# A change to a kernel

A Trainium2 kernel in raw Bass. Each change is traced through the code before it is run; then its result is given, and at the end why.

## The inputs

The reference program's inputs, by name, type and shape:

~~~text
x: float32 [6250, 256]
src: int32 [200000]
dst: int32 [200000]
L0_gnn_W: float32 [4, 256, 64]
L0_gnn_a_src: float32 [4, 64]
L0_gnn_a_dst: float32 [4, 64]
L0_mix_Wqkv: float32 [256, 768]
L0_mix_Wout: float32 [256, 256]
L0_mix_gamma: float32 [256]
L0_ffn_W_gat: float32 [256, 16]
L0_ffn_att_src: float32 [4, 4]
L0_ffn_att_dst: float32 [4, 4]
L0_ffn_b_gat: float32 [16]
L0_ffn_ln_gamma: float32 [16]
L0_ffn_ln_beta: float32 [16]
L0_ffn_W1: float32 [4, 256, 512]
L0_ffn_b1: float32 [4, 512]
L0_ffn_W2: float32 [4, 512, 256]
L0_ffn_b2: float32 [4, 256]
L0_ffn_edge_index: int32 [2, 131072]
~~~

## The kernel

This version passes the check below. Parts that the changes do not touch are left out, as marked.

~~~python
from contextlib import ExitStack, contextmanager
import concourse.bass as bass
from concourse import mybir
ALU = mybir.AluOpType
ACT = mybir.ActivationFunctionType
AX = mybir.AxisListType
F32 = mybir.dt.float32
I32 = mybir.dt.int32
BF16 = mybir.dt.bfloat16
P = 128
N = 6250
D = 256
H = 4
TILES = -(-N // P)
NPAD = TILES * P
LAST = N - (TILES - 1) * P
HIS = -(-NPAD // 256)
E1 = 200000
E2 = 131072
OFF_WINDOW = 16000.0
UNIT = 4
ROW = 1176
UNITS = ROW // UNIT
BLOCK = 256
WIDE = E2 // P + BLOCK
# ... lines 26 to 33 stand in the diff
FREE_LOTS = 6
LOT = 8
BIG = 1.0e38
EPS = 1e-5
FIRST_UNITS = 184
PLACED_WITH_NODES = 48
# ... lines 40 to 45 stand in the diff
ROWS = H * (BUNDLE + 1)
LINE = ROWS + 1
def stand_apart(engine, sem):
# ... lines 49 to 55 left out
        self.slope = slope
        self.width = width // H
        self.row = width + H
# ... lines 59 to 65 stand in the diff
    def __init__(self, engine, sem, start=0):
        self.engine, self.sem, self.n = engine, sem, start
    def __call__(self, ins):
# ... lines 69 to 71 left out
class Network:
    def __init__(self, dve, link):
        self.dve, self.link = dve, link
# ... lines 75 to 83 left out
    def clean(self, a, b, gap):
        def halves(ap):
            v = ap.rearrange("p (n q k) -> p n q k", q=2, k=gap)
            return v[:, :, 0, :], v[:, :, 1, :]
        self.exchange(*halves(b), *halves(a))
    def sort(self, a, b, smallest, largest):
        size = smallest
        while size <= largest:
            self.fold(a, b, size)
            a, b = b, a
            yield
            gap = size // 4
            while gap:
                self.clean(a, b, gap)
                a, b = b, a
                gap //= 2
                yield
            size *= 2
# ... lines 102 to 104 left out
def stage(nc):
    with ExitStack() as s:
        held = []
        def sem(name):
            held.append(s.enter_context(nc.semaphore(name)))
            return held[-1]
        yield sem
# ... lines 112 to 116 left out
def build_program(nc, x, src, dst, gw, gas, gad, wqkv, wout, gamma, wgat, fas, fad, bgat, lng, lnb,
# ... lines 118 to 120 left out
    with ExitStack() as ctx:
# ... lines 122 to 148 left out
        summed, kept = ctx.enter_context(ExitStack()), ctx.enter_context(ExitStack())
        key_max = kept.enter_context(nc.sbuf_tensor("in_k_max", [P, D], F32))
        tables = StepTables(nc, kept, gnn)
        behind = (kept.enter_context(nc.sbuf_tensor("edges_sorted_behind", [P, STREAM_UNITS * UNIT], F32)),
                  kept.enter_context(nc.sbuf_tensor("edges_unit_place_behind", [P, STREAM_UNITS], I32)))
        with stage(nc) as sem:
            constants(nc, c, sem)
        with ExitStack() as shared:
            window_hot = shared.enter_context(nc.sbuf_tensor("gnn_window_onehot", [P, gnn.grid], F32))
            rows = SortedRows(nc, shared)
            with stage(nc) as sem:
                scatter = UnitScatter(c, d, rows, behind)
                nodes_and_keys(nc, c, sem, d, x, gw, gas, gad, wqkv, src, dst, edges, rows, window_ends, key_max, gnn, ffn, tables,
# ... lines 162 to 164 left out
        with stage(nc) as sem:
            acc = stream(nc, summed, c, sem, d, gnn, tables, x, wqkv, wout, gamma, key_max, scatter)
# ... lines 167 to 180 left out
class Consts:
    def __init__(self, nc, ctx):
        def sb(name, shape, dt=F32):
            return ctx.enter_context(nc.sbuf_tensor(name, shape, dt))
        self.row_i = sb("iota_row_i", [P, P], I32)
        self.col_i = sb("iota_col_i", [P, 1], I32)
        self.row = sb("iota_row", [P, P])
        self.lo = sb("iota_lo", [P, 2])
        self.ident = sb("identity", [P, P])
        self.ones = sb("ones", [P, P])
        self.before = sb("before", [P, P])
# ... lines 192 to 201 left out
def constants(nc, c, sem):
    made_iota, cs = sem("made_iota"), sem("const_step")
    with nc.sbuf_tensor("shifted_row", [P, P], I32) as shr, nc.sbuf_tensor("shifted_col", [P, 1], I32) as shc, \
# ... lines 205 to 207 left out
        def _(pool):
            pool.iota(c.row_i[:], [[1, P]], 0, 0).then_inc(made_iota, 1)
            pool.iota(c.col_i[:], [[0, 1]], 0, 1).then_inc(made_iota, 1)
# ... lines 211 to 228 left out
def transposes(nc, pe, act, jobs, ps, given, taken, ident):
    banks = ps.shape[1]
    if pe is not None:
        for j, (ins, _, _) in enumerate(jobs):
            if j >= banks:
                pe.wait_ge(taken, j - banks + 1)
            for q, a in enumerate(ins):
                w = a.free_size()
                last = pe.transpose(ps[0:w, j % banks, q * P:(q + 1) * P], a, ident)
            last.then_inc(given, 1)
    if act is not None:
        for j, (_, o, view) in enumerate(jobs):
            act.wait_ge(given, j + 1)
            act.copy(o, view(ps[:, j % banks, :])).then_inc(taken, 1)
def nodes_and_keys(nc, c, sem, d, x, gw, gas, gad, wqkv, src, dst, edges, rows, window_ends, KM, gnn, ffn, tables, window_hot,
                   scatter):
    GT = 7
# ... lines 246 to 248 left out
    T = E2 // P
# ... lines 250 to 252 left out
    loaded, step, measured, rooted, ahead = (sem("in_" + n) for n in ("weights_in", "step", "measured", "rooted", "xn_ready"))
    turned, copied, projected, taken_z, taken_k = (sem("in_" + n) for n in ("turned", "copied", "projected", "z_taken", "k_taken"))
    stored = [sem("z_stored%d" % k) for k in range(RING)]
# ... lines 256 to 262 stand in the diff
        X = sb("in_x", [P, 2, GT, D])
        XT = sb("in_xn_transposed", [P, RING, 2, P])
        WZ = sb("in_w_graph", [P, 2, D + 2 * H])
# ... lines 266 to 271 left out
        i1 = sb("gnn_edges_i", [R1, 2, T1], I32)
        p1 = sb("gnn_edges_p", [R1, T1, 2])
        pad = sb("pad_pairs", [P, P, 2])
        fill = sb("fill_keys", [P, ffn.grid])
        PAIR = sb("edges_pairs_i", [P, 2, T], I32)
        WI = sb("edges_bits", [P, T], I32)
        WF = sb("edges_window", [P, T])
        KEY = sb("edges_keys", [P, WIDE])
        TWO = sb("edges_two", [P, T])
        FILL = sb("edges_fill", [P, TILES], I32)
# ... lines 282 to 287 stand in the diff
        UC = sb("edges_units", [P, TILES])
        UNTIL = sb("edges_units_until", [P, TILES])
        CHUNKS = sb("edges_chunks", [P, TILES])
        OFF = sb("edges_unit_offset", [P, TILES])
        UI = sb("edges_unit_id_i", [P, UNITS], I32)
        UB = sb("edges_unit_bits", [P, UNITS], I32)
# ... lines 294 to 300 left out
        pe_tables = s.enter_context(nc.psum_tensor("tables_ps", [P, 512], F32))
        ps = s.enter_context(nc.psum_tensor("edges_ps", [P, 512], F32))
        making = StepMaking(nc, s, c, sem, d, gnn, tables, window_hot, pe_tables)
# ... lines 304 to 316 stand in the diff
            link(dve.tensor_scalar(LEFT[:].bitcast(I32), two_i[:, 0:TILES], 30, None, ALU.logical_shift_right))
            link(dve.tensor_scalar(CI[:], LEFT[:].bitcast(I32), 8, None, ALU.logical_shift_left))
            link(dve.tensor_tensor(CI[:], CI[:], LEFT[:].bitcast(I32), ALU.subtract))
            link(dve.tensor_scalar(CI[:], CI[:], 13, None, ALU.logical_shift_left))
            link(dve.tensor_tensor(FILL[:], FILL[:], CI[:], ALU.bitwise_or))
            yield
            dve.wait_ge(keys_in, 32)
# ... lines 324 to 327 left out
            yield
            link(dve.tensor_scalar(key_i[:, 0:T], WI[:], 21, None, ALU.logical_shift_left))
            link(dve.tensor_scalar(WI[:], PAIR[:, 1, :], P - 1, None, ALU.bitwise_and))
            yield
            link(dve.tensor_scalar(WI[:], WI[:], 13, None, ALU.logical_shift_left))
            link(dve.tensor_tensor(key_i[:, 0:T], key_i[:, 0:T], WI[:], ALU.bitwise_or))
            yield
            link(dve.tensor_scalar(PAIR[:, 0, :], PAIR[:, 0, :], float(N - 1), None, ALU.min))
            link(dve.tensor_tensor(key_i[:, 0:T], key_i[:, 0:T], PAIR[:, 0, :], ALU.bitwise_or))
            yield
            link(dve.tensor_tensor(key_i[:, 0:T], key_i[:, 0:T], two_i[:], ALU.bitwise_or))
            link(dve.scalar_tensor_tensor(KEY[:, 0:T], WF[:], float(TILES), KEY[:, 0:T], ALU.is_lt, ALU.mult))
            yield
            net = Network(dve, link)
            fill = slice(T, WIDE)
# ... lines 343 to 351 stand in the diff
            link(dve.tensor_copy(LEFT[:], CI[:]))
            for q in range(UNIT - 1):
                link(dve.scalar_tensor_tensor(KEY[:, T + q * TILES:T + (q + 1) * TILES], LEFT[:], float(UNIT - 1 - q),
                                              FILL[:].bitcast(F32), ALU.is_lt, ALU.mult))
            link(dve.tensor_tensor(UC[:], CNT[:], LEFT[:], ALU.subtract))
            link(dve.tensor_scalar(UC[:], UC[:], 1.0 / UNIT, None, ALU.mult))
            at["units"] = link.n
# ... lines 359 to 365 stand in the diff
            link(dve.tensor_tensor(a[:, BLOCK:T // 2], b[:, BLOCK:T // 2], a[:, T - BLOCK:T], ALU.max))
            link(dve.tensor_tensor(a[:, T - BLOCK:T], b[:, BLOCK:T // 2], a[:, T - BLOCK:T], ALU.min))
            yield
            net.clean(a, b, BLOCK)
            yield
            a, b = rows.keys[:], KEY[:]
            gap = BLOCK // 2
            while gap:
                net.clean(a, b, gap)
                a, b = b, a
                gap //= 2
                yield
            dve.wait_ge(summed, 1)
            link(dve.tensor_scalar(CHUNKS[:], ps[:, 0:TILES], float(P // UNIT - 1), None, ALU.add))
# ... lines 380 to 396 left out
            dve.wait_ge(iota, 1)
# ... lines 398 to 413 left out
        def _(dve):
            link = Chain(dve, step)
            pairs = Chain(dve, paired)
# ... lines 417 to 421 left out
            keys = sort_keys(dve)
# ... lines 423 to 441 left out
            def take(v):
                dve.wait_ge(projected, v + 1)
                rows = LAST if v == TILES - 1 else P
# ... lines 445 to 449 left out
                dve.tensor_tensor(KM[0:rows, :], KM[0:rows, :], PK[0:rows, v % 2, 0:D], ALU.max).then_inc(taken_k, 1)
            next(keys)
            next(keys)
            dve.wait_ge(loaded, 16 * 5)
# ... lines 454 to 463 left out
            for k in range(2):
                dve.wait_ge(pairs_in[k], 16)
                pairs(dve.tensor_copy(p1[:, :, k], i1[:, k, :]))
            for g in range(GROUPS):
                for q in range(GT):
                    if g + 1 < GROUPS:
# ... lines 470 to 473 left out
                        if q >= 3:
                            for a in range((q - 3) * 2, min((q - 2) * 2, GT)):
# ... lines 476 to 481 stand in the diff
                        next(steps)
                    take(g * GT + q)
            for _ in keys:
# ... lines 485 to 487 left out
        def _(sp):
            def load(g):
# ... lines 490 to 494 left out
                else:
                    full = TILES - 1
                    sp.dma_start(X[:, g % 2, 0:GT - 1], x[g * GT * P:full * P, :].rearrange("(w i) d -> i w d", i=P)
                                 ).then_inc(x_in[g % 2], 16)
                    sp.dma_start(X[0:LAST, g % 2, GT - 1, :], x[full * P:N, :]).then_inc(x_in[g % 2], 16)
            load(0)
            for k in range(2):
                sp.dma_start(WZ[:, k, 0:D].rearrange("i (h d) -> i h d", h=H),
                             gw[:, k * P:(k + 1) * P, :].rearrange("h i d -> i h d")).then_inc(loaded, 16)
            sp.dma_start(AS[:, 0, :], gas.rearrange("h d -> (h d)").partition_broadcast(P)).then_inc(loaded, 16)
            sp.dma_start(AS[:, 1, :], gad.rearrange("h d -> (h d)").partition_broadcast(P)).then_inc(loaded, 16)
            sp.dma_start(WK[:], wqkv[:, D:2 * D].rearrange("(k i) d -> i k d", k=2)).then_inc(loaded, 16)
            for k in range(2):
                sp.dma_start(PAIR[:, k, :], edges[k].rearrange("(p t) -> p t", p=P)).then_inc(keys_in, 16)
# ... lines 509 to 511 left out
            sp.wait_ge(paired, 3)
            rest = gnn.grid * P - E1
            n = next(r for r in range(P, 0, -1) if rest % r == 0 and rest // r <= P)
# ... lines 515 to 523 stand in the diff
                sp.wait_ge(copied, v + 1)
                sp.dma_start(tile_rows(d["xt"], v), XT[:, v % RING].rearrange("p k i -> p (k i)")).then_inc(xt_stored[v % RING], 16)
                sp.wait_ge(taken_z, v + 1)
# ... lines 527 to 534 left out
        def _(pool):
            pool.iota(UI[:], [[1, UNITS]], 0, 0).then_inc(iota, 1)
            making.gpsimd(pool)
            pool.wait_ge(pairs_stored, 48)
            while scatter.done < PLACED_WITH_NODES:
                part = (scatter.done + LOT - 1) * PLACE_PARTS // UNITS
                pool.wait_ge(sorting, at["places", part])
                scatter.share(pool, LOT)
        @block.tensor
        def _(pe):
# ... lines 545 to 564 left out
                last.then_inc(projected, 1)
            pe.wait_ge(step, at["weights"])
            turn(0)
# ... lines 568 to 573 stand in the diff
                    pe.matmul(ps[:, P:P + TILES], c.before[:], UC[:], start=True, stop=True).then_inc(summed, 1)
                making.tensor(pe, v)
                if v + 2 < TILES:
                    turn(v + 2)
        @block.scalar
        def _(act):
# ... lines 580 to 596 left out
            def count_over(w):
                act.wait_ge(sorting, at["window_of_edges"])
                if w >= 2:
                    act.wait_ge(counted, w - 1)
                act.activation(SIDE[:, w % 2, :], WF[:], ACT.Sign, bias=HALF[:, w:w + 1], accum_out=OVER[:, w:w + 1]
                               ).then_inc(counted, 1)
# ... lines 603 to 615 left out
class StepTables:
    def __init__(self, nc, kept, g):
        def keep(name, shape, dt=F32):
            return kept.enter_context(nc.sbuf_tensor(g.tag + name, shape, dt))
        self.dst = keep("_local_dst", [P, g.grid])
        self.src = keep("_src", [P, g.grid], I32)
# ... lines 622 to 629 stand in the diff
        self.loaded, self.step, self.given, self.made = (sem(t + n) for n in ("_rows_loaded", "_table_step", "_table_pe", "_step_iota"))
        self.line_stored, self.line_in, self.ends_stored, self.ends_in = (
            sem(t + n) for n in ("_line_stored", "_line_in", "_ends_stored", "_ends_in"))
# ... lines 633 to 636 left out
        S, NB = BUNDLE, BUNDLES
        def sb(name, shape, dt=F32):
            return s.enter_context(nc.sbuf_tensor(t + name, shape, dt))
# ... lines 640 to 652 left out
        self.past = sb("_past", [P, B, TILES])
# ... lines 654 to 659 left out
        self.before = sb("_end_before", [1, 1])
# ... lines 661 to 674 left out
        self.at = {}
    def vector(self, dve):
        c, g, B, at, ps = self.c, self.g, self.B, self.at, self.ps
        S, NB = BUNDLE, BUNDLES
        R, cmp1, sums, win, AB, cnt, inc, off, doff = (self.R, self.cmp1, self.sums, self.win, self.AB, self.cnt, self.inc, self.off,
                                                       self.doff)
        sid, past, pastd, wstep, cstep, SR, RES, BE, LK, WT = (self.sid, self.past, self.pastd, self.wstep, self.cstep, self.SR, self.RES,
                                                               self.BE, self.LK, self.WT)
        first, last = self.ends[:, 0:B], self.ends[:, B:2 * B]
        link = Chain(dve, self.step)
# ... lines 685 to 691 left out
        dve.wait_ge(self.loaded, 16)
# ... lines 693 to 753 left out
        for k in range(2):
            link(dve.tensor_scalar(WT[:, k, 1:LINE].rearrange("n (h u) -> n h u", h=H)[:, :, 0:S],
                                   bcast(LK[:, k, :].unsqueeze(1), [NB, H, S]), 1.0, BIG, ALU.subtract, ALU.mult))
        at["line_resets"] = link.n
        link(dve.tensor_tensor(LK[:, 0, 0:1], BE[:, 0, 0:1], BE[:, 2, 0:1], ALU.is_equal))
        link(dve.tensor_copy(self.W0F[:], self.W0[:]))
        link(dve.tensor_scalar(self.W0F[:], self.W0F[:], -float(P), BE[:, 0, 0:1], ALU.mult, ALU.add))
        link(dve.tensor_scalar(self.FO[:], c.row[0:NB, :], self.W0F[:, 0:1], LK[:, 0, 0:1], ALU.is_equal, ALU.mult))
        at["firsts"] = link.n
        yield
    def sync(self, sp, v, pairs_stored):
        t, d, g, B, at, step, line, edge_line = self.t, self.d, self.g, self.B, self.at, self.step, self.line, self.edge_line
        S, NB = BUNDLE, BUNDLES
        if v == 5:
            sp.wait_ge(pairs_stored, 48)
            sp.dma_start(self.R.rearrange("p b e k -> p b (e k)"),
                         d[t + "_pairs"].rearrange("(b c e) k -> c b (e k)", c=P, e=P)).then_inc(self.loaded, 16)
# ... lines 771 to 806 stand in the diff
            sp.wait_ge(step, at["firsts"])
            sp.dma_start(d[t + "_first_onehot"], self.FO[:]).then_inc(self.marks_stored, 16)
    def stored_all(self, sp):
        sp.wait_ge(self.line_in, 32)
        sp.wait_ge(self.marks_stored, 80)
    def gpsimd(self, pool):
        pool.iota(self.sid_i[:], [[P, self.B]], 0, 1).then_inc(self.made, 1)
# ... lines 814 to 819 left out
    def tensor(self, pe, v):
        c, B, ps, at = self.c, self.B, self.ps, self.at
        if v == self.VECTOR_AT[1] + 1:
            pe.wait_ge(self.step, at["sums"])
            pe.matmul(ps[:, 2 * P:2 * P + 2 * (TILES + 1)], c.ones[:], self.sums[:].rearrange("p k w -> p (k w)"),
                      start=True, stop=True).then_inc(self.given, 1)
        if v == self.VECTOR_AT[2] + 1:
            pe.wait_ge(self.step, at["wstep"])
            pe.transpose(ps[0:B, 0:P], self.wstep[:], c.ident[:]).then_inc(self.given, 1)
# ... lines 829 to 845 stand in the diff
class LookUp:
    def __init__(self, nc, s, c, sem, d, g, e, window_hot, places=None):
# ... lines 848 to 855 left out
        def sb(name, shape, dt=F32):
            return s.enter_context(nc.sbuf_tensor(t + name, shape, dt))
# ... lines 858 to 868 left out
    def pairs(self, engine, body):
# ... lines 870 to 885 left out
    def vector(self, dve):
        link = Chain(dve, self.chain)
# ... lines 888 to 902 left out
        def mask(i, n):
# ... lines 904 to 906 left out
            dve.tensor_scalar(self.OHT[:, n].rearrange("p u e -> p (u e)"), self.DR[:, n].rearrange("p u e -> p (u e)"),
                              self.c.lo[:, 0:1], None, ALU.is_equal).then_inc(self.onehot, 1)
# ... lines 909 to 982 left out
class Mix:
    def __init__(self, nc, s, c, sem, d, x, wqkv, wout, gamma, key_max):
        def sb(name, shape, dt=F32):
            return s.enter_context(nc.sbuf_tensor("mix_" + name, shape, dt))
# ... lines 987 to 996 left out
        self.B = sb("v_or_q_turned", [P, 2, D])
# ... lines 998 to 1005 left out
        ps = s.enter_context(nc.psum_tensor("mix_ps", [P, 2, 512], F32))
        self.PA, self.PB = ps[:, 0, :], ps[:, 1, :]
        (self.weights_in, self.step, self.spread, self.kv, self.shifted, self.expd, self.summed, self.kept) = (
            sem("ctx_" + n) for n in ("weights_in", "step", "spread", "kv", "shifted", "exp", "summed", "kept"))
# ... lines 1010 to 1020 left out
    def rows(self, ap, i):
# ... lines 1022 to 1027 left out
    def load(self, sp, half):
        first = self.KEYS // 13
# ... lines 1030 to 1039 left out
        if 0 <= t < TILES:
            if t >= 4:
                sp.wait_ge(self.out, t - 3)
            rows = LAST if t == TILES - 1 else P
            sp.dma_start(self.XR[0:rows, t % 4, :], self.x[t * P:t * P + rows, :]).then_inc(self.x_in[t % 4], 16)
    def store(self, sp, half):
        t = half - self.QUERIES // 13
        if 0 <= t < TILES:
            sp.wait_ge(self.out, t + 1)
            sp.dma_start(self.rows(self.d["xm"], t), self.MO[:, t % 2, :]).then_inc(self.stored[t % 2], 16)
# ... lines 1050 to 1054 left out
    def tensor(self, pe, st):
# ... lines 1056 to 1078 left out
        if t >= 0:
            n, rows = t % 2, LAST if t == TILES - 1 else P
# ... lines 1081 to 1090 left out
            last.then_inc(self.summed, 1)
# ... lines 1092 to 1143 left out
    def vector(self, dve, st):
# ... lines 1145 to 1158 left out
        if t >= 0:
            dve.wait_ge(self.kv, t + 1)
            if t >= 2:
                dve.wait_ge(self.summed, t - 1)
            dve.tensor_tensor(self.A[:, t % 2, :], PA[:, 0:D], self.KB[:], ALU.subtract).then_inc(self.shifted, 1)
            dve.tensor_copy(self.B[:, t % 2, :], PA[:, D:2 * D]).then_inc(self.shifted, 1)
        t = self.at(st, self.KEYS, 12)
        if t >= 0:
            dve.wait_ge(self.summed, t + 1)
# ... lines 1168 to 1221 left out
def stream(nc, kept, c, sem, d, g, e, x, wqkv, wout, gamma, key_max, scatter):
    t = g.tag
    S, NB = BUNDLE, BUNDLES
    F = g.width + 1
    BUF = 4
# ... lines 1227 to 1229 left out
    AT_ONCE = BUNDLES_AT_ONCE
# ... lines 1231 to 1235 left out
    for _ in range(NB):
# ... lines 1237 to 1243 left out
        sem(t + "_" + n) for n in ("rows_cleared", "scores_packed", "scores_turned", "runs_scanned", "line_made", "line_taken",
                                   "line_scanned", "carried", "carry_taken", "scores_shifted"))
    rows_weighed, w_turned, weighed, dipped, faded, link_step, onehot = (
        sem(t + "_" + n) for n in ("rows_weighed", "weights_turned", "weighed", "fade_rows", "faded", "score_step", "onehot"))
    scaled, scaled_too, multiplied, added, rescaled, zeroed, made = (
        sem(t + "_" + n) for n in ("rows_scaled", "rows_scaled_too", "step_summed", "step_added", "sums_rescaled", "sums_zeroed",
                                   "selectors_made"))
    with ExitStack() as s2:
        def sb(name, shape, dt=F32):
            return s2.enter_context(nc.sbuf_tensor(t + name, shape, dt))
# ... lines 1254 to 1261 left out
        X = sb("_run_maximum", [ROWS, GAP + P])
# ... lines 1263 to 1273 left out
        ps = s2.enter_context(nc.psum_tensor(t + "_step_ps", [P, BUF, 512], F32))
# ... lines 1275 to 1288 left out
        def _(sp):
            def load_together(m):
                n, first, past = m % 2, m * AT_ONCE, (m + 1) * AT_ONCE
                if m >= 2:
                    sp.wait_ge(shifted, 2 * AT_ONCE * (m - 1))
                for h in range(H):
                    sp.dma_start(RR[h * (S + 1):h * (S + 1) + S, n],
                                 d[t + "_resets"][first * S:past * S].rearrange("(g u) e -> u g e", u=S)).then_inc(resets_in[n], 16)
# ... lines 1297 to 1428 left out
        def _(dve):
            link = Chain(dve, link_step)
            def hot(piece):
# ... lines 1432 to 1434 left out
                dve.tensor_tensor(OH[:, piece % 2], bcast(e.dst[:, cut].unsqueeze(2), [P, PIECE, P]),
                                  bcast(c.row[:].unsqueeze(1), [P, PIECE, P]), ALU.is_equal).then_inc(onehot, 1)
# ... lines 1437 to 1467 left out
            def shift(j):
# ... lines 1469 to 1476 left out
                dve.tensor_tensor(AR[:, 0:P], p_row, MB[:], ALU.subtract).then_inc(shifted, 1)
# ... lines 1478 to 1496 left out
            def rescale(i, w):
                dve.wait_ge(faded, i + 1)
                dve.wait_ge(added, i * S)
                to = of_window(w).rearrange("p (h f) -> p h f", h=H)
# ... lines 1501 to 1503 left out
            def add(st, w):
# ... lines 1505 to 1507 left out
                to = of_window(w)
                dve.tensor_tensor(to, to, ps[:, st % BUF, 0:g.row], ALU.add).then_inc(added, 1)
# ... lines 1510 to 1515 left out
            dve.tensor_scalar(B4[:], c.row[:, 0:H], float(S + 1), None, ALU.mult).then_inc(made, 1)
            dve.tensor_scalar(SEL[:], c.row[:, 0:2], float(LOW), None, ALU.mult).then_inc(made, 1)
            dve.wait_ge(made, 2)
            dve.tensor_scalar(B4[:], B4[:], c.lo[:, 0:1], None, ALU.is_equal).then_inc(made, 1)
            dve.tensor_scalar(SEL[:], SEL[:], c.lo[:, 0:1], None, ALU.is_equal).then_inc(made, 1)
# ... lines 1521 to 1570 left out
class SortedRows:
    def __init__(self, nc, kept):
        def keep(name, shape, dt=F32):
            return kept.enter_context(nc.sbuf_tensor("edges_" + name, shape, dt))
        self.keys = keep("sorted", [P, WIDE])
        self.unit = keep("unit_place", [P, UNITS], I32)
class UnitScatter:
    def __init__(self, c, d, rows, behind):
        self.keys, self.unit, self.done, self.first = rows.keys, rows.unit, 0, 0
# ... lines 1580 to 1583 left out
        self.late_stored, self.late_loaded = (c.held.enter_context(c.nc.semaphore("late_units_" + n)) for n in ("stored", "loaded"))
# ... lines 1585 to 1605 left out
        self.keys, self.unit, self.first = self.behind_keys, self.behind_unit, FIRST_UNITS
        self.share(pool, STREAM_UNITS)
        self.landed(pool, self.done)
    def keep_late(self, sp):
        late = FIRST_UNITS + STREAM_UNITS
        sp.dma_start(self.behind_keys[:], self.keys[:, FIRST_UNITS * UNIT:late * UNIT]).then_inc(self.late_stored, 16)
        sp.dma_start(self.behind_unit[:], self.unit[:, FIRST_UNITS:late]).then_inc(self.late_stored, 16)
        sp.dma_start(self.late_keys, self.keys[:, late * UNIT:UNITS * UNIT]).then_inc(self.late_stored, 16)
        sp.dma_start(self.late_unit, self.unit[:, late:UNITS]).then_inc(self.late_stored, 16)
        sp.wait_ge(self.late_stored, 64)
    def load_late(self, sp, keys, unit):
        self.keys, self.unit, self.first = keys, unit, FIRST_UNITS + STREAM_UNITS
        sp.dma_start(keys[:], self.late_keys).then_inc(self.late_loaded, 16)
# ... lines 1619 to 1628 left out
        def sb(held, name, shape, dt=F32):
            return held.enter_context(nc.sbuf_tensor(g.tag + name, shape, dt))
# ... lines 1631 to 1637 left out
class ChunkMaking:
    def __init__(self, nc, s, c, sem, d, g, e, window_ends, window_hot, resets):
        t = g.tag
        self.t, self.c, self.d, self.g, self.e, self.ends, self.window_hot = t, c, d, g, e, window_ends, window_hot
        self.B = g.grid // P
        self.loaded, self.step, self.made, self.given, self.turned, self.taken, self.line_stored, self.line_in, self.stored = (
            sem(t + n) for n in (
                "_keys_loaded", "_table_step", "_chunk_iota", "_table_pe", "_cols_turned", "_cols_taken", "_line_stored", "_line_in",
                "_marks_stored"))
        self.rows_stored = sem(t + "_local_rows_stored")
        def sb(name, shape, dt=F32):
            return s.enter_context(nc.sbuf_tensor(t + name, shape, dt))
        B = self.B
# ... lines 1651 to 1657 left out
        self.past = sb("_past", [P, B, TILES])
# ... lines 1659 to 1664 left out
        self.ps = s.enter_context(nc.psum_tensor(t + "_table_ps", [P, 512], F32))
        self.pt = s.enter_context(nc.psum_tensor(t + "_cols_ps", [P, 2, 512], F32))
        self.line = d[t + "_window_line"]
        self.at = {}
    def iota(self, pool):
        pool.iota(self.sid_i[:], [[P, self.B]], 0, 1).then_inc(self.made, 1)
# ... lines 1671 to 1673 left out
        e, g, B, ends, at = self.e, self.g, self.B, self.ends, self.at
        link = self.link = Chain(dve, self.step)
# ... lines 1676 to 1690 left out
    def vector(self, dve):
        e, g, at, link, WX = self.e, self.g, self.at, self.link, self.WX
        KR, SK, SL, RES = self.KR, self.SK, self.SL, self.RES
        dve.wait_ge(self.loaded, 16)
        a, b = KR[:].rearrange("p b e -> p (b e)"), SK[:].rearrange("p b e -> p (b e)")
        passes = 0
        for _ in Network(dve, link).sort(a, b, 2 * UNIT, P):
# ... lines 1698 to 1726 left out
    def load_keys(self, sp):
        sp.dma_start(self.KR[:], self.d[self.t + "_keys"].rearrange("(b c e) -> c b e", c=P, e=P)).then_inc(self.loaded, 16)
# ... lines 1729 to 1736 left out
    def turn_windows(self, pe):
        pe.wait_ge(self.step, self.at["windows"])
        pe.transpose(self.ps[0:self.B, 0:P], self.wchunk[:], self.c.ident[:]).then_inc(self.given, 1)
    def turn_columns(self, pe):
        for k in range(2 * self.B):
            if k % self.B == 0:
                pe.wait_ge(self.step, self.at["rows" if k else "sources"])
# ... lines 1744 to 1746 left out
    def keep_columns(self, act):
        for k in range(2 * self.B):
            to = self.e.dst if k >= self.B else self.e.src
            b = k % self.B
            act.wait_ge(self.turned, k + 1)
            act.copy(to[:, b * P:(b + 1) * P], self.pt[:, k % 2, 0:P]).then_inc(self.taken, 1)
class EdgeGather:
    def __init__(self, nc, kept, c, d, g, e):
        self.rows, self.src, self.chunks, self.done = d[g.tag + "_rows"], e.src, g.chunks, 0
# ... lines 1756 to 1762 left out
    def share(self, pool, n, marks=None):
        end = min(self.chunks, self.done + n)
        for k in range(self.done, end):
# ... lines 1766 to 1771 left out
            pool.indirect_dma_start(out=self.out[:, j % GATHERED, u, :], out_offset=None, in_=self.rows,
                                    in_offset=bass.IndirectOffsetOnAxis(ap=self.src[:, k:k + 1], axis=0)
                                    ).then_inc(self.got[j % GATHERED], 16)
        self.done = end
class Experts:
# ... lines 1777 to 1783 stand in the diff
        E, HC, GT = self.E, self.HC, self.GT
        self.c, self.d, self.given = c, d, (w1, b1, w2, b2)
        self.W1 = sb("w1", [P, E, 2, self.HID])
# ... lines 1787 to 1801 left out
        steps, before = [], None
# ... lines 1803 to 1816 left out
        for step in steps:
# ... lines 1818 to 1825 left out
        first = j * per + late * self.EARLY
# ... lines 1827 to 1844 left out
        for step in self.part(j, late):
# ... lines 1846 to 1859 left out
        for step in steps:
# ... lines 1861 to 1890 left out
        for step in self.part(j, late):
# ... lines 1892 to 1911 left out
        for step in self.part(j, late):
# ... lines 1913 to 1929 left out
def edge_stream(nc, kept, c, sem, d, g, e, gather, w1, b1, w2, b2):
    t = g.tag
    NB = g.chunks // SPAN
# ... lines 1933 to 1940 left out
    ready, link_step, packed, e_turned, shifted, rows_weighed, w_turned, weighed, scaled, joined = (sem(t + n) for n in (
# ... lines 1942 to 1946 left out
    states_stored = [sem("%s_states_stored%d" % (t, k)) for k in range(2)]
    empty_made, empty_stored = sem(t + "_empty_made"), sem(t + "_empty_stored")
    with ExitStack() as s2:
        def sb(name, shape, dt=F32):
            return s2.enter_context(nc.sbuf_tensor(t + name, shape, dt))
# ... lines 1952 to 1979 left out
        ps = s2.enter_context(nc.psum_tensor(t + "_sum_ps", [P, 2, 512], F32))
# ... lines 1981 to 1991 left out
        def _(sp):
# ... lines 1993 to 1999 left out
            def keep_states(j):
                sp.wait_ge(state_kept, j + 1)
                sp.dma_start(d[t + "_states"][j].rearrange("p u x -> p (u x)"), STATES[:, j % 2].rearrange("p u x -> p (u x)")
                             ).then_inc(states_stored[j % 2], 16)
# ... lines 2004 to 2013 left out
                    keep_states(j - 1)
            keep_states(NB - 1)
# ... lines 2016 to 2022 stand in the diff
            def marks(i, lot):
                if lot == 0:
# ... lines 2025 to 2032 left out
        def _(pe):
            def bundle(j, first):
# ... lines 2035 to 2042 left out
                if not first:
                    pe.wait_ge(weighed, j)
                    pe.wait_ge(joined, j)
# ... lines 2046 to 2049 left out
                pe.wait_ge(joined, j + 1)
# ... lines 2051 to 2063 left out
        def _(act):
# ... lines 2065 to 2067 left out
            def copy_states(j):
                n = j % 2
                act.wait_ge(state_summed, j + 1)
                if j >= 2:
                    act.wait_ge(states_stored[n], 16 * (j // 2))
# ... lines 2073 to 2083 left out
            for j in range(NB):
# ... lines 2085 to 2099 left out
                act.copy(ZW[:, :, SUMS:COLS], p_x.rearrange("p (h u) -> p u h", h=H)).then_inc(joined, 1)
# ... lines 2101 to 2108 left out
        def _(dve):
            link = Chain(dve, link_step)
            def hot(j, q):
# ... lines 2112 to 2115 left out
                dve.tensor_tensor(OH[:, q % 2], bcast(e.dst[:, cut].unsqueeze(2), [P, PIECE, P]),
                                  bcast(c.row[:].unsqueeze(1), [P, PIECE, P]), ALU.is_equal).then_inc(onehot, 1)
# ... lines 2118 to 2125 left out
            def shift(j):
# ... lines 2127 to 2133 left out
                dve.tensor_tensor(AR[:], p_row[:, 0:P], MB[:], ALU.subtract).then_inc(shifted, 1)
# ... lines 2135 to 2146 left out
            def align(j):
# ... lines 2148 to 2164 left out
                dve.tensor_tensor(FA[:], XC[:], CB[:, n], ALU.subtract).then_inc(aligned, 1)
# ... lines 2166 to 2206 left out
def finish(nc, c, sem, d, g, e, ACC, sums, gate, bgat, lng, lnb, out):
    t = g.tag
    NB, S = g.chunks // SPAN, SPAN
# ... lines 2210 to 2215 left out
    with ExitStack() as s2:
        def sb(name, shape, dt=F32):
            return s2.enter_context(nc.sbuf_tensor(t + name, shape, dt))
# ... lines 2219 to 2238 left out
        def _(dve):
# ... lines 2240 to 2246 left out
            dve.tensor_tensor(DX[:, 1], OWN[:], TOP[:], ALU.subtract).then_inc(done, 1)
# ... lines 2248 to 2272 left out
def nodes_between(nc, c, sem, d, acc, wgat, fas, fad, scatter, g, e, window_ends, window_hot, gather):
    W = D // H
    E = 4
    GT = 7
# ... lines 2277 to 2279 left out
    step, loaded, made, x_out, turned, copied, projected, scored, rows_out = (
        sem("mid_" + n) for n in ("step", "loaded", "xn", "x1", "turned", "copied", "projected", "scored", "rows_out"))
# ... lines 2282 to 2294 left out
    with ExitStack() as s:
        def sb(name, shape, dt=F32):
            return s.enter_context(nc.sbuf_tensor("mid_" + name, shape, dt))
# ... lines 2298 to 2308 left out
        LK = sb("late_keys", [P, LATE_UNITS * UNIT])
# ... lines 2310 to 2317 left out
        at = {}
        sums = acc[:, 0:TILES, :].rearrange("p w (h f) -> p (w h) f", h=H)
        @block.vector
        def _(dve):
            link = Chain(dve, step)
            chunks.windows(dve)
            dve.wait_ge(loaded, 48)
# ... lines 2325 to 2366 left out
        def _(sp):
            scatter.load_late(sp, LK, LU)
            sp.dma_start(WG[:, :, 0:16], wgat.rearrange("(k i) e -> i k e", k=2)).then_inc(loaded, 16)
            sp.dma_start(AT[:, 0, :], fas.rearrange("h e -> (h e)").partition_broadcast(P)).then_inc(loaded, 16)
            sp.dma_start(AT[:, 1, :], fad.rearrange("h e -> (h e)").partition_broadcast(P)).then_inc(loaded, 16)
            def rows(ap, i):
                return ap.rearrange("(g t i) d -> g i t d", t=GT, i=P)[bass.ds(i, 1)].rearrange("g i t d -> (g i) t d")
            def go(i, n, early):
                if not early:
                    sp.wait_ge(x_out, i - 1)
                sp.dma_start(XM[:, n], rows(d["xm"], i)).then_inc(xm_in[n], 16)
# ... lines 2378 to 2381 left out
            def store(i, n):
                sp.wait_ge(x_out, i + 1)
                sp.dma_start(rows(d["x1"], i), X1[:, n]).then_inc(x_stored[n], 16)
                sp.wait_ge(rows_out, (i + 1) * GT)
                sp.dma_start(rows(d["ffn_rows"], i), HO[:, n]).then_inc(h_stored[n], 16)
# ... lines 2387 to 2468 left out
class Gates:
    E = 4
    def __init__(self, nc, s, c, sem, acc, gate, bgat, lng, lnb):
        self.c, self.acc, self.gate, self.given = c, acc, gate, (bgat, lng, lnb)
        self.step, self.loaded, self.rooted, self.expd = (sem("gate_" + n) for n in ("step", "loaded", "rooted", "exp"))
        def sb(name, shape):
            return s.enter_context(nc.sbuf_tensor("gate_" + name, shape, F32))
# ... lines 2476 to 2486 left out
        self.at = {}
    def load(self, act):
        for k, a in enumerate(self.given):
            act.dma_start(self.BP[:, k, :], a.partition_broadcast(P)).then_inc(self.loaded, 16)
# ... lines 2491 to 2493 left out
        acc, gate, at, rooted, expd = self.acc, self.gate, self.at, self.rooted, self.expd
        link = Chain(dve, self.step)
# ... lines 2496 to 2536 left out
        V, SC, at = self.V, self.SC, self.at
# ... lines 2538 to 2541 left out
class ExpertSums:
    E, GT, RING, OUT = 4, 4, 6, 3
    GROUPS = -(-TILES // GT)
    def __init__(self, nc, kept, c, d):
        def sem(name):
            return c.held.enter_context(nc.semaphore("sum_" + name))
        self.d = d
        self.Y = kept.enter_context(nc.sbuf_tensor("sum_expert_rows", [P, self.RING, self.GT, self.E, D], F32))
        self.X = kept.enter_context(nc.sbuf_tensor("sum_x", [P, self.RING, self.GT, D], F32))
# ... lines 2551 to 2558 left out
        n, first, end = i % self.RING, i * self.GT * P, min((i + 1) * self.GT, TILES) * P
# ... lines 2560 to 2565 left out
class Weighing:
    def __init__(self, nc, s, sums, out, gate):
        self.sums, self.out, self.gate = sums, out, gate
        self.O = s.enter_context(nc.sbuf_tensor("sum_out", [P, sums.OUT, sums.GT, D], F32))
    def vector(self, dve):
        sums, gate, O = self.sums, self.gate, self.O
        E, GT, GROUPS, RING, OUT = sums.E, sums.GT, sums.GROUPS, sums.RING, sums.OUT
        for i in range(GROUPS):
# ... lines 2574 to 2577 left out
            for e in range(E):
                for q in range(sums.tiles(i)):
# ... lines 2580 to 2582 left out
                    of = sums.X[:, n, q, :] if e == 0 else O[:, m, q, :]
# ... lines 2584 to 2587 left out
        GT, GROUPS, OUT = sums.GT, sums.GROUPS, sums.OUT
# ... lines 2589 to 2620 left out
~~~

## The check

Each version is built for the chip and then run in the instruction-level simulator with its race detector on. The run must end, and the outputs must be finite and agree with the reference within bounds. A version can fail by a data race, a semaphore race, a deadlock, NaN or inf, wrong values, a read of memory that it has not written, or a refusal by the build. The simulator fills memory that was never written with NaN and refuses most reads of bytes that still belong to an earlier tile. The race detector takes semaphore waits and drains, with what follows from them, as order. Queue order serves between TensorE's matmuls and transposes, except in the row-tile case below; on another engine it does not order a compute instruction's write after an earlier compute instruction's read, whatever the distance. It also counts as data races, when nothing orders them, two engines on one PSUM bank and 32-partition quadrant, reads included; two matmuls from different row tiles of one tiling mode into one bank and quadrant; and two Pool instructions in which different Q7 cores both read or both write the same 16 partitions, the cores being counted from each operand's start partition. A wait on an engine's compute instruction covers its earlier compute instructions. Most reads of SBUF or PSUM bytes last written under another tensor's name are refused, padding included.

## Change 1, to the kernel above

~~~diff
--- before.py
+++ after.py
@@ -26,8 +26,9 @@
 SPAN = 32
 GATHERED = 6
 BUNDLES_AT_ONCE = 2
-EDGE_CHUNKS = 1216
-EDGE_GRID = 1280
+EDGE_CHUNKS = 1120
+EDGE_GRID = 1152
+JOINED = 4
 ROOM = EDGE_GRID * P // UNIT
 FILLER = 2.498046875
 AHEAD = 136
@@ -40,6 +41,7 @@
 STREAM_UNITS = 48
 KEYS_PER_TILE = 4
 PLACE_PARTS = 6
+FILLS_BETWEEN = 12
 LATE_UNITS = UNITS - FIRST_UNITS - STREAM_UNITS
 BUNDLE = 26
 BUNDLES = 62
@@ -59,7 +61,7 @@
 class Edges:
     def __init__(self, tag, chunks, grid, slope):
         self.tag, self.chunks, self.grid, self.slope = tag, chunks, grid, slope
-        full = (E2 // P + TILES * (UNIT - 1)) // UNIT * P
+        full = (JOINED * (E2 // P) + (TILES + JOINED - 1) * (UNIT - 1)) // UNIT * (P // JOINED)
         assert (full + TILES * (P // UNIT - 1)) // (P // UNIT) <= chunks and chunks % SPAN == 0 and chunks < grid
         assert E2 // P + TILES * (UNIT - 1) <= ROW <= WIDE and E2 // P == 4 * BLOCK
 class Chain:
@@ -256,7 +258,8 @@
     xt_stored = [sem("xt_stored%d" % k) for k in range(RING)]
     pairs_in = [sem("pairs_in%d" % k) for k in range(2)]
     paired, pairs_stored = sem("edges_paired"), sem("pairs_stored")
-    keys_in, sorting, iota, counted, summed = (sem("edges_" + n) for n in ("loaded", "step", "iota", "counted", "summed"))
+    keys_in, sorting, iota, counted, summed, joined, swapped = (
+        sem("edges_" + n) for n in ("loaded", "step", "iota", "counted", "summed", "joined", "swapped"))
     with ExitStack() as s:
         def sb(name, shape, dt=F32):
             return s.enter_context(nc.sbuf_tensor(name, shape, dt))
@@ -282,6 +285,11 @@
         SIDE = sb("edges_side_of_window", [P, 2, T])
         HALF = sb("edges_half_under_window", [P, TILES + 1])
         OVER = sb("edges_over_less_under", [P, TILES + 1])
+        SWAP = SIDE[:, 0, :]
+        JOIN = sb("edges_rows_joined", [P, P])
+        ABOVE = sb("edges_keys_above_row", [P, 1])
+        TOTAL = sb("edges_over_of_joined", [P, TILES + 1])
+        FROM = sb("edges_from_window", [P, TILES + 1])
         CNT = sb("edges_count", [P, TILES])
         CI = sb("edges_count_i", [P, TILES], I32)
         LEFT = sb("edges_left_of_unit", [P, TILES])
@@ -304,13 +312,21 @@
         block = s.enter_context(nc.Block())
         key_i = KEY[:].bitcast(I32)
         two_i = TWO[:].bitcast(I32)
-        at = {}
+        at, swap_at = {}, {}
         def tile_rows(ap, v):
             return ap[v * P:(v + 1) * P, :]
         def sort_keys(dve):
             link = Chain(dve, sorting)
             link(dve.memset(TWO[:], 2.0))
             link(dve.memset(KEY[:], 0.0))
+            yield
+            link(dve.tensor_scalar(JOIN[:].bitcast(I32), c.row_i[:], P // JOINED - 1, None, ALU.bitwise_and))
+            link(dve.tensor_scalar(ABOVE[:].bitcast(I32), c.col_i[:], P // JOINED - 1, None, ALU.bitwise_and))
+            link(dve.tensor_copy(JOIN[:], JOIN[:].bitcast(I32)))
+            link(dve.tensor_copy(ABOVE[:], ABOVE[:].bitcast(I32)))
+            link(dve.tensor_scalar(JOIN[:], JOIN[:], ABOVE[:, 0:1], None, ALU.is_equal))
+            link(dve.tensor_tensor(ABOVE[:], c.lo[:, 0:1], ABOVE[:], ALU.subtract))
+            link(dve.tensor_scalar(ABOVE[:], ABOVE[:], float(T * JOINED // P), None, ALU.mult))
             yield
             link(dve.tensor_scalar(FILL[:], c.row_i[:, 0:TILES], 21, None, ALU.logical_shift_left))
             link(dve.tensor_tensor(FILL[:], FILL[:], two_i[:, 0:TILES], ALU.bitwise_or))
@@ -343,9 +359,28 @@
             yield from net.sort(KEY[:, 0:T], rows.keys[:, 0:T], 2, BLOCK)
             a, b = KEY[:, 0:T], rows.keys[:, 0:T]
             yield from net.sort(a, b, 2 * BLOCK, T)
-            dve.wait_ge(counted, TILES + 1)
-            link(dve.tensor_tensor(CNT[:], OVER[:, 0:TILES], OVER[:, 1:TILES + 1], ALU.subtract))
-            link(dve.tensor_scalar(CNT[:], CNT[:], 0.5, None, ALU.mult))
+            a, b = b, a
+            third = P // JOINED
+            def larger(first, past):
+                link(dve.tensor_tensor(a[first:past], a[first:past], SWAP[first:past, ::-1], ALU.max))
+            def smaller(first, past):
+                link(dve.tensor_tensor(a[first:past], a[first:past], SWAP[first:past, ::-1], ALU.min))
+            def clean_rows():
+                nonlocal a, b
+                gap = T // 2
+                while gap:
+                    net.clean(a, b, gap)
+                    a, b = b, a
+                    gap //= 2
+                    yield
+            at["swap", 0] = link.n
+            yield
+            dve.wait_ge(joined, 1)
+            link(dve.tensor_copy(TOTAL[:], ps[:, 2 * P:2 * P + TILES + 1]))
+            link(dve.tensor_scalar(FROM[:], TOTAL[:], TOTAL[:, TILES:TILES + 1], 0.5, ALU.subtract, ALU.mult))
+            link(dve.tensor_scalar(TOTAL[:], FROM[:], ABOVE[:, 0:1], 0.0, ALU.subtract, ALU.max))
+            link(dve.tensor_scalar(FROM[:], TOTAL[:], float(T), None, ALU.min))
+            link(dve.tensor_tensor(CNT[:], FROM[:, 0:TILES], FROM[:, 1:TILES + 1], ALU.subtract))
             link(dve.tensor_scalar(CNT[:], CNT[:], float(UNIT - 1), None, ALU.add))
             link(dve.tensor_copy(CI[:], CNT[:]))
             link(dve.tensor_scalar(CI[:], CI[:], UNIT - 1, None, ALU.bitwise_and))
@@ -359,7 +394,32 @@
             yield
             link(dve.tensor_tensor_scan(UNTIL[:], UC[:], c.zeros[:, 0:TILES], 0.0, ALU.add, ALU.add))
             yield
-            yield from net.sort(KEY[:, fill], rows.keys[:, fill], 2, BLOCK)
+            fills = net.sort(KEY[:, fill], rows.keys[:, fill], 2, BLOCK)
+            for _ in range(FILLS_BETWEEN):
+                next(fills)
+                yield
+            dve.wait_ge(swapped, 16 * 2)
+            larger(0, 2 * third)
+            smaller(2 * third, P)
+            yield
+            yield from clean_rows()
+            at["swap", 1] = link.n
+            yield
+            for _ in range(FILLS_BETWEEN):
+                next(fills)
+                yield
+            dve.wait_ge(swapped, 16 * 6)
+            larger(0, 2 * third)
+            smaller(2 * third, P)
+            at["swap", 2] = link.n
+            yield
+            yield from fills
+            dve.wait_ge(swapped, 16 * 10)
+            for k in range(JOINED):
+                (smaller if k % 2 else larger)(k * third, (k + 1) * third)
+            yield
+            yield from clean_rows()
+            a, b = b, a
             net.exchange(a[:, T - BLOCK:T], rows.keys[:, fill][:, ::-1], b[:, T - BLOCK:T], KEY[:, fill][:, ::-1])
             yield
             net.exchange(a[:, 0:BLOCK], a[:, T // 2:T // 2 + BLOCK], b[:, 0:BLOCK], b[:, T // 2:T // 2 + BLOCK])
@@ -476,6 +536,9 @@
                                 norm(g + 1, a)
                     for _ in range(KEYS_PER_TILE):
                         next(keys, None)
+                        for k in range(3):
+                            if ("swap", k) in at and k not in swap_at:
+                                swap_at[k] = g * GT + q
                         if "units" in at and "sums_after" not in at:
                             at["sums_after"] = g * GT + q
                     if g * GT + q in making.VECTOR_AT:
@@ -515,9 +578,20 @@
             sp.dma_start(d["gnn_pairs"][E1:, :].rearrange("(p t) k -> p t k", p=n), pad[0:n, 0:rest // n, :]
                          ).then_inc(pairs_stored, 16)
             sp.dma_start(d["ffn_keys"].rearrange("(p t) -> p t", p=P), fill[:]).then_inc(pairs_stored, 16)
+            partners = (((0, 2), (1, 3), (2, 0), (3, 1)), ((0, 3), (1, 2), (2, 1), (3, 0)), ((0, 1), (1, 0), (2, 3), (3, 2)))
+            third = P // JOINED
+            def swap(k):
+                sp.wait_ge(counted, TILES + 1)
+                sp.wait_ge(sorting, at["swap", k])
+                pairs = ((0, 2, 2), (2, 0, 2)) if k == 0 else tuple((to, of, 1) for to, of in partners[k])
+                for to, of, n in pairs:
+                    sp.dma_start(SWAP[to * third:(to + n) * third], rows.keys[of * third:(of + n) * third, 0:T]).then_inc(swapped, 16)
             for v in range(TILES):
                 if v % GT == 0 and v and v // GT + 1 < GROUPS:
                     load(v // GT + 1)
+                for k in swap_at:
+                    if swap_at[k] == v:
+                        swap(k)
                 if v == 3:
                     sp.wait_ge(paired, 5)
                     sp.dma_start(d["gnn_pairs"][0:E1, :].rearrange("(p t) k -> p t k", p=R1), p1[:]).then_inc(pairs_stored, 16)
@@ -568,6 +642,9 @@
             turn(1)
             for v in range(TILES):
                 project(v)
+                if v == at["sums_after"]:
+                    pe.wait_ge(counted, TILES + 1)
+                    pe.matmul(ps[:, 2 * P:2 * P + TILES + 1], JOIN[:], OVER[:], start=True, stop=True).then_inc(joined, 1)
                 if v == at["sums_after"]:
                     pe.wait_ge(sorting, at["units"])
                     pe.matmul(ps[:, 0:TILES], c.ones[:], UC[:], start=True, stop=True)
@@ -622,8 +699,8 @@
         self.window = keep("_window_of_step", [1, g.grid], I32)
         self.ed = keep("_dst_score_of_edge", [P, g.grid, H])
 class StepMaking:
-    VECTOR_AT = (1, 9, 12, 15, 31, 33, 34, 40)
-    TURNS_FROM = 36
+    VECTOR_AT = (1, 9, 12, 17, 35, 37, 39, 43)
+    TURNS_FROM = 41
     def __init__(self, nc, s, c, sem, d, g, e, window_hot, ps):
         t, B = g.tag, g.blocks
         self.t, self.c, self.d, self.g, self.e, self.window_hot, self.B, self.ps = t, c, d, g, e, window_hot, B, ps
@@ -771,36 +848,36 @@
             sp.wait_ge(step, 1)
             for k in range(2):
                 sp.dma_start(edge_line[k:k + 1, 0:1], self.before[:]).then_inc(self.ends_stored, 16)
-        if v == 15:
+        if v == 17:
             sp.wait_ge(step, at["line"])
             sp.dma_start(line.rearrange("(b c) -> b c", c=P), self.wrow_i[:]).then_inc(self.line_stored, 16)
-        if v == 16:
+        if v == 18:
             sp.wait_ge(self.line_stored, 16)
             sp.dma_start(self.WE[:], line.partition_broadcast(P)).then_inc(self.line_in, 16)
             sp.dma_start(self.e.window[:], line.rearrange("(o s) -> o s", o=1)).then_inc(self.line_in, 16)
             sp.dma_start(self.W0[:], line[0:NB * S].rearrange("(n u) -> n u", u=S)[:, 0:1]).then_inc(self.ends_in, 16)
-        if v == 32:
+        if v == 36:
             sp.wait_ge(step, at["run_resets"])
             sp.dma_start(d[t + "_resets"].rearrange("(b c) e -> c b e", c=P), self.RES[:]).then_inc(self.rows_stored, 16)
-        if v == 35:
+        if v == 40:
             sp.wait_ge(step, at["step_end_rows"])
             for k in range(2):
                 sp.dma_start(edge_line[k, 1:1 + g.grid].rearrange("(b c) -> b c", c=P), self.SER[k * B:(k + 1) * B, :]
                              ).then_inc(self.ends_stored, 16)
-        if v == 36:
+        if v == 41:
             sp.wait_ge(self.ends_stored, 64)
             for k, (row, shift) in enumerate(((0, 1), (1, 1), (1, 0))):
                 sp.dma_start(self.BE[:, k, :], edge_line[row, shift:shift + NB * S].rearrange("(n u) -> n u", u=S)
                              ).then_inc(self.ends_in, 16)
             sp.wait_ge(step, at["local_rows"])
             sp.dma_start(d[t + "_local_rows"].rearrange("(b c) e -> c b e", c=P), self.LOC[:]).then_inc(self.marks_stored, 16)
-        if v == 41:
+        if v == 44:
             sp.wait_ge(step, at["link_resets"])
             sp.wait_ge(self.rows_stored, 16)
             for k, col in enumerate((0, P)):
                 sp.dma_start(d[t + "_resets"][0:NB * S, col:col + 1].rearrange("(n u) x -> n (u x)", u=S), self.BM[:, k, :]
                              ).then_inc(self.marks_stored, 16)
-        if v == 44:
+        if v == 46:
             sp.wait_ge(step, at["line_resets"])
             sp.dma_start(d[t + "_line_resets"].rearrange("n k y -> n (k y)"), self.WT[:].rearrange("n k y -> n (k y)")
                          ).then_inc(self.marks_stored, 16)
@@ -829,17 +906,20 @@
         if v == self.VECTOR_AT[4] + 1:
             pe.wait_ge(self.step, at["step_ends"])
             pe.transpose(ps[0:2 * B, P:2 * P], self.SE[:], c.ident[:]).then_inc(self.given, 1)
-        b = v - self.TURNS_FROM
-        if 0 <= b < B:
+        for b in self.blocks_of(v):
             pe.wait_ge(self.step, at["step_rows"])
             if b >= 1:
                 pe.wait_ge(self.taken, 2 * b)
             for q in range(2):
                 last = pe.transpose(ps[:, q * P:(q + 1) * P], self.SR[:, b, :, q], c.ident[:])
             last.then_inc(self.turned, 1)
+    def blocks_of(self, v):
+        b = v - self.TURNS_FROM
+        if b < 0:
+            return range(0)
+        return range(b, self.B if v == TILES - 1 else b + 1)
     def scalar(self, act, v):
-        b = v - self.TURNS_FROM
-        if 0 <= b < self.B:
+        for b in self.blocks_of(v):
             act.wait_ge(self.turned, b + 1)
             for q, to in enumerate((self.e.src, self.e.dst)):
                 act.copy(to[:, b * P:(b + 1) * P], self.ps[:, q * P:(q + 1) * P]).then_inc(self.taken, 1)
@@ -1777,7 +1857,7 @@
     E, HID, GT = 4, 512, 4
     HC = HID // P
     GROUPS = -(-TILES // GT)
-    EARLY, LATE = 8, 4
+    EARLY, LATE = 9, 4
     def __init__(self, nc, s, c, sem, d, w1, b1, w2, b2):
         def sb(name, shape, dt=F32):
             return s.enter_context(nc.sbuf_tensor("exp_" + name, shape, dt))
@@ -2016,7 +2096,7 @@
             experts.sync(sp, NB, 0)
             sp.wait_ge(empty_stored, 16)
             for k in range(2):
-                sp.wait_ge(states_stored[k], 16 * (NB // 2))
+                sp.wait_ge(states_stored[k], 16 * len(range(k, NB, 2)))
             experts.stored_all(sp)
         @block.gpsimd
         def _(pool):
~~~

### Trace

1. The diff, in order.
- Constants: `EDGE_CHUNKS` 1120, `EDGE_GRID` 1152, `JOINED = 4`, `FILLS_BETWEEN = 12`.
- `Edges`: a new bound `full`.
- Semaphores `joined` and `swapped`. Buffers `JOIN`, `ABOVE`, `TOTAL`, `FROM`; `SWAP` is a view of `SIDE[:, 0, :]`.
- `sort_keys`: a mask is built, `CNT` comes from a PSUM sum over four rows, and three cross-partition merges are interleaved with the fill sort.
- The DVE loop records `swap_at`; SP issues `swap(k)`; PE adds a matmul into `ps[:, 256:306]`.
- `StepMaking`: `VECTOR_AT`, `TURNS_FROM`, the `sync` tile numbers, and `blocks_of`.
- `Experts.EARLY` 9; the final `states_stored` waits.

2. Bounds. T = 1024, TILES = 49. `full` = (4096 + 52·3)//4 · 32 = 1063·32 = 34016. Adding 49·31 = 1519 gives 35535, and //32 gives 1110 ≤ 1120. 1120 = 35·32, and 1120 < 1152. Is 52 partial units per joined group right? Four rows cut one descending sequence, so at most 49 + 3 row-window pieces exist, each padded by at most 3. The assert holds and is sound, provided the four rows really become one sorted sequence (step 4).

3. Where does the row sort leave its data? Sizes 2 to 256 take 1+…+8 = 36 passes, even, so the data is in `KEY`. Sizes 512 and 1024 take 9+10 = 19, odd, so it is in `rows.keys`. The caller's `a, b = b, a` then makes `a` = `rows.keys`, which is what `swap` reads. `clean_rows` makes 10 passes (gap 512 to 1), so `a` is again `rows.keys` each time. The last `a, b = b, a` gives `a` = `KEY`, `b` = `rows.keys`, and `net.exchange(a[:, T - BLOCK:T], …, b[:, T - BLOCK:T], KEY[:, fill]…)` writes its first pair from its second, as `clean` does. The fill sort takes 36 passes and ends in `KEY[:, fill]`, the source named there. Parity closes.

4. The merge. Groups are 32 partitions.
- Swap 0 pairs 0↔2 and 1↔3; max of the row with the reversed partner stays in 0 and 1, min in 2 and 3. After cleaning, (0,2) is a descending A and (1,3) a descending B, each 2048 long.
- Swap 1 pairs 0↔3 and 1↔2, that is A[k] with B[2047−k]. Group 0 holds U[0:1024]; group 1 holds U[1024:] reversed; group 2 holds the end of L; group 3 holds the start of L reversed.
- Must rows be cleaned before swap 2? U[i] against U[1024+i] is group 0 at i with group 1 at 1023−i, which `SWAP[…, ::-1]` gives. Groups 2 and 3 meet likewise. Max goes to the even group and min to the odd, and each row stays bitonic, reversed or not.
- The final cleaning sorts them: order 0, 1, 2, 3. No cleaning is missing.

5. Counts. `JOIN[i,j]` = (j%32 == i%32), symmetric, so the matmul sums `OVER` over the four rows. `ABOVE` = (p − p%32)·32 = 1024·group. `FROM[w]` = half of (TOTAL[w] − TOTAL[49]), the keys in windows w to 48; larger windows sort first. Clamping `FROM − ABOVE` to 0..1024 gives the row's own share, and neighbouring differences give `CNT`. Values are at most 4096, exact in fp32. For CNT = 0, LEFT = 3, no fill key is made and UC = 0.

6. First writers. PE reads `JOIN` after `pe.wait_ge(counted, TILES + 1)`. Is DVE's write ordered? ACT's `count_over` waits `sorting` at `window_of_edges`, whose `WF` follows the `keys_in` wait, two yields after `JOIN` on the same chain; `counted` comes from ACT. Transitive order holds. `OVER` is covered by `counted` itself. `ps` is one bank: DVE copies `TOTAL` out before `at["units"]`, and PE waits `sorting` at `units` before its next write there. The clear by `start=True` hits no open group.

7. `SWAP` storage. ACT writes `SIDE[:, 0, :]` for even w; `swap` waits `counted` ≥ 50, all of them. The tensor name is unchanged. The DMAs: 2, then 4, then 4, so the waits 32, 96 and 160 are the full totals. The Trainium skill warns in its DMA page that a shared semaphore can fill early from a later DMA; here batch 1 is issued only after `sorting` passes `at["swap", 1]`, behind DVE's wait of 32, and batch 2 likewise behind 96. Every batch's threshold is its own full sum. No early fill.

Reuse: batch 2 overwrites `SWAP` only after both reads counted by `at["swap", 2]`. While a batch is in flight DVE writes only `rows.keys[:, fill]` and `KEY[:, fill]`, columns 1024 and up, disjoint from `0:T`.

8. Operands of `larger`/`smaller`: partitions 0:64, 64:128, then 32-row slices; both SBUF inputs start in the same quadrant, and the output coincides exactly with one input. `JOIN`'s integer-to-float copy is in place with the same element size. Legal on these lines.

9. Is every swap issued and can SP block DVE? By the printed yields, `at["swap", 0]` falls in next 64, the joined wait in next 65. Two nexts precede the loop, then tile v takes 3+4v to 6+4v, so both are tile 15 and `sums_after` = 15. Twelve fill steps lead to the 32-wait at next 79, tile 19. Swap 1: next 90, tile 21; 96-wait at 103, tile 25, where swap 2 is also recorded; 160-wait at 116, tile 28. All three precede tile 48, so `swap_at` has all keys. A hidden yield would shift these only slightly.

10. Deadlock at tile 15. DVE waits `joined` before `take(15)`. PE gives it after `project(15)`, whose two-deep `PK` needs only takes through 13. SP is at v = 15 waiting `counted`; stores of tiles through 14 are issued. ACT can copy at most tile 16, since `turn(17)` follows this PE wait. The value of `RING` and the count schedule are left out, but with a ring of at least 2 no store of tile 15 is needed. At v = 21 `load(4)` comes before `swap(1)`, so the norms starting at tile 24 have their data. The cycle does not close.

11. StepMaking. Line: DVE 17, SP 17 then 18, used at 37. `run_resets`: 35 then 36. `step_ends`: 35, PE 36, next step 37. `step_end_rows`: SP 40, after 37 and 39. Ends load at 41, before DVE 43. `link_resets` 44, `line_resets` 46. Each move follows the producer's tile.

Turns: 1612 steps imply 13 blocks in a 128-multiple grid, a value partly left out. From 41, tiles 41 to 47 take b = 0..6; tile 48 takes 7..12. PE at b = 8 waits `taken` 16, which ACT's b = 7 gives after `turned` 8. Both walk the same list, so the bursts alternate and terminate.

12. Odd NB. 35 chunks groups: stores on semaphore 0 are 18, on 1 are 17; `16 * len(range(k, NB, 2))` gives 288 and 272. The old formula would give 272 twice and miss the last. In-loop `16 * (j // 2)` is right for either parity. `turn_columns` and `keep_columns` both use `k % 2` over 18 turns. Experts: 35·13 = 455 parts where 38·12 = 456 stood; the step list is left out, so its fit is not shown. Space growth is about 1 KiB, against `fill` shrinking by 512 bytes; the total cannot be formed.

13. Weighing. No fault is met in the printed lines. The riskiest new access is the DMA into `SWAP`, over ACT's scratch and DVE's earlier reads; `sp.wait_ge(counted, TILES + 1)` and `sp.wait_ge(sorting, at["swap", k])` close it. What stays open is the unseen expert schedule and lines depending on an even NB. The forecast is a pass.

Verdict before the run: it passes the check (chance of passing: 79 in 100).

### Result

The version passed the check. It also gave the right result on a Trainium2 chip.

## Why change 1 passed

A near version deadlocked:

~~~text
DeadlockException: Deadlock detected!
simulate(): machine quiescent with 25 timeline(s) still parked — deadlock:
  core 0 I-1318: parked on SemWait { wait: SyncWait { sync_type: semaphore, id: 122, ant_name: Some("in_z_taken"), wait_mode: sem_ge_imm, wait_value: Some(17), wait_reg: None }, receive_overhead_ns: 0 }
  core 0 I-1548: parked on SemWait { wait: SyncWait { sync_type: semaphore, id: 137, ant_name: Some("edges_step"), wait_mode: sem_ge_imm, wait_value: Some(316), wait_reg: None }, receive_overhead_ns: 8 }
[cut]
~~~

From that version to this one:

~~~diff
--- before.py
+++ after.py
@@ -643,5 +643,5 @@
             for v in range(TILES):
                 project(v)
-                if v == 16:
+                if v == at["sums_after"]:
                     pe.wait_ge(counted, TILES + 1)
                     pe.matmul(ps[:, 2 * P:2 * P + TILES + 1], JOIN[:], OVER[:], start=True, stop=True).then_inc(joined, 1)
@@ -1858,5 +1858,5 @@
     HC = HID // P
     GROUPS = -(-TILES // GT)
-    EARLY, LATE = 8, 4
+    EARLY, LATE = 9, 4
     def __init__(self, nc, s, c, sem, d, w1, b1, w2, b2):
         def sb(name, shape, dt=F32):
~~~

The easiest break is at tile 15 on TensorE. By the printed yields, DVE reaches `dve.wait_ge(joined, 1)` there, and the same segment of `sort_keys` sets `at["units"]`. So `sums_after` is 15. TensorE must issue the `joined` matmul before it waits on `at["units"]`, because DVE makes those units only after `joined`. The line `if v == at["sums_after"]:` puts the matmul in the same tile, in front of that wait.

The near version had `if v == 16:`. TensorE at tile 15 then stopped at `pe.wait_ge(sorting, at["units"])`, while the matmul that frees DVE stood one tile later in its own stream. DVE waited for TensorE and TensorE for DVE.

The message names neither wait of this pair; the parked list is cut. `in_z_taken` at 17 fits SP at v = 16, where `sp.wait_ge(taken_z, v + 1)` needs 17 and `project(16)` was never reached. `edges_step` at 316 is likely Pool's wait on `at["places", part]`, since the printed links put the units far lower. Both are likely victims.

The rule comes from the code: an instruction stream cannot pass a wait whose producer needs a later instruction of that stream.

The trace in hindsight. The forecast was right. Step 10 decided it, with step 9's tile count: `joined` comes "after `project(15)`", before DVE's `take(15)`. Step 6 adds that the next TensorE write waits on `at["units"]`, but neither step says outright that the two TensorE parts would deadlock in the other order. No step that carried the forecast is false. Step 7's "DVE writes only" is too wide: it holds for the two key buffers, but while batch 0 is in flight DVE also writes `TOTAL`, `FROM`, `CNT` and `UC`, which no swap touches. Step 6 rested on the left-out lines that write `WF`, step 10 on the unseen `RING` and count schedule, step 12 on the unseen expert steps and space total. The pass settles that the build fits and that the run ends with right values under the check; the chip run gave the right result too.

To carry over. When a cross-engine handshake is added at a tile number, compute the tile at which the other engine waits for it, and check that its producer stands before every wait in its own stream that depends on it.
